# A change to a kernel

A Trainium2 kernel in raw Bass. Each change is traced through the code before it is run; then its result is given, and at the end why.

## The reference

~~~python
import numpy as np
import jax
import jax.numpy as jnp
def _softmax(x, axis=-1):
    return jax.nn.softmax(x, axis=axis)
def _gelu(x):
    return jax.nn.gelu(x, approximate=True)
def _silu(x):
    return jax.nn.silu(x)
def _sigmoid(x):
    return jax.nn.sigmoid(x)
def _layernorm(x, axis=-1, eps=1e-05):
    m = jnp.mean(x, axis=axis, keepdims=True)
    v = jnp.var(x, axis=axis, keepdims=True)
    return (x - m) / jnp.sqrt(v + eps)
def _scatter_add(tgt, idx, src, axis=0):
    return tgt.at[idx].add(src)
def _segment_sum(src, seg, n):
    return jax.ops.segment_sum(src, seg, n)
kernel_name = 'mk_sandwich_d1_jaxref_r4_96e569'
def setup_inputs(seed: int=0):
    np.random.seed(seed)
    _w = jnp.asarray
    def _L0_attn_setup():
        import jax, jax.numpy as jnp
        import numpy as np
        import math
        FRAME_SIZE = 144
        GAMMA = 0.5
        NUM_HEADS = 32
        def rotate_half(x):
            x1, x2 = jnp.split(x, 2, axis=-1)
            return jnp.concatenate([-x2, x1], axis=-1)
        def apply_rope(x, freqs):
            return x * jnp.cos(freqs) + rotate_half(x) * jnp.sin(freqs)
        def rope_freqs(length, dim):
            theta = 10000.0 ** (-jnp.arange(0, dim, 2, dtype=jnp.float32) / dim)
            f = jnp.arange(length, dtype=jnp.float32)[:, None] * theta[None, :]
            return jnp.concatenate([f, f], axis=-1)
        key = jax.random.key(seed)
        ks = jax.random.split(key, 9)
        B, T, C = (2, 512, 512)
        s = 0.02
        return {'hidden_states': jax.random.normal(ks[0], (B, T, C), jnp.float32), 'Wq': jax.random.normal(ks[1], (C, C), jnp.float32) * s, 'bq': jnp.zeros((C,), jnp.float32), 'Wk': jax.random.normal(ks[2], (C, C), jnp.float32) * s, 'bk': jnp.zeros((C,), jnp.float32), 'Wv': jax.random.normal(ks[3], (C, C), jnp.float32) * s, 'bv': jnp.zeros((C,), jnp.float32), 'Wo': jax.random.normal(ks[4], (C, C), jnp.float32) * s, 'bo': jnp.zeros((C,), jnp.float32)}
    _L0_attn_in = _L0_attn_setup()
    def _L0_ffn_setup():
        import jax, jax.numpy as jnp
        import numpy as np
        HIDDEN = 512
        INTER = 1408
        B, S = (2, 512)
        def _ternary(key, shape):
            return jax.random.randint(key, shape, -1, 2).astype(jnp.float32)
        key = jax.random.key(seed)
        ks = jax.random.split(key, 7)
        x = jax.random.normal(ks[0], (B, S, HIDDEN), dtype=jnp.float32)
        gate_w = _ternary(ks[1], (INTER, HIDDEN))
        up_w = _ternary(ks[2], (INTER, HIDDEN))
        down_w = _ternary(ks[3], (HIDDEN, INTER))
        gate_s = jax.random.uniform(ks[4], (INTER,), minval=0.01, maxval=0.1, dtype=jnp.float32)
        up_s = jax.random.uniform(ks[5], (INTER,), minval=0.01, maxval=0.1, dtype=jnp.float32)
        down_s = jax.random.uniform(ks[6], (HIDDEN,), minval=0.01, maxval=0.1, dtype=jnp.float32)
        return {'x': x, 'gate_w': gate_w, 'up_w': up_w, 'down_w': down_w, 'gate_s': gate_s, 'up_s': up_s, 'down_s': down_s}
    _L0_ffn_in = _L0_ffn_setup()
    _d = {'L0_attn_hidden_states': _L0_attn_in['hidden_states'], 'L0_attn_Wq': _L0_attn_in['Wq'], 'L0_attn_bq': _L0_attn_in['bq'], 'L0_attn_Wk': _L0_attn_in['Wk'], 'L0_attn_bk': _L0_attn_in['bk'], 'L0_attn_Wv': _L0_attn_in['Wv'], 'L0_attn_bv': _L0_attn_in['bv'], 'L0_attn_Wo': _L0_attn_in['Wo'], 'L0_attn_bo': _L0_attn_in['bo'], 'L0_ffn_gate_w': _L0_ffn_in['gate_w'], 'L0_ffn_up_w': _L0_ffn_in['up_w'], 'L0_ffn_down_w': _L0_ffn_in['down_w'], 'L0_ffn_gate_s': _L0_ffn_in['gate_s'], 'L0_ffn_up_s': _L0_ffn_in['up_s'], 'L0_ffn_down_s': _L0_ffn_in['down_s']}
    _x0 = _d['L0_attn_hidden_states']
    _d['L0_attn_hidden_states'] = jax.random.normal(jax.random.fold_in(jax.random.key(seed), 1), (16, 512, 512), dtype=_x0.dtype)
    del _x0
    return _d
def reference(L0_attn_hidden_states, L0_attn_Wq, L0_attn_bq, L0_attn_Wk, L0_attn_bk, L0_attn_Wv, L0_attn_bv, L0_attn_Wo, L0_attn_bo, L0_ffn_gate_w, L0_ffn_up_w, L0_ffn_down_w, L0_ffn_gate_s, L0_ffn_up_s, L0_ffn_down_s):
    def _L0_attn_ref(hidden_states, Wq, bq, Wk, bk, Wv, bv, Wo, bo):
        import jax, jax.numpy as jnp
        import numpy as np
        import math
        FRAME_SIZE = 144
        GAMMA = 0.5
        NUM_HEADS = 32
        def rotate_half(x):
            x1, x2 = jnp.split(x, 2, axis=-1)
            return jnp.concatenate([-x2, x1], axis=-1)
        def apply_rope(x, freqs):
            return x * jnp.cos(freqs) + rotate_half(x) * jnp.sin(freqs)
        def rope_freqs(length, dim):
            theta = 10000.0 ** (-jnp.arange(0, dim, 2, dtype=jnp.float32) / dim)
            f = jnp.arange(length, dtype=jnp.float32)[:, None] * theta[None, :]
            return jnp.concatenate([f, f], axis=-1)
        B, T, C = hidden_states.shape
        H = NUM_HEADS
        dh = C // H
        def split_heads(x):
            return x.reshape(B, T, H, dh).transpose(0, 2, 1, 3)
        q = split_heads(hidden_states @ Wq.T + bq)
        k = split_heads(hidden_states @ Wk.T + bk)
        v = split_heads(hidden_states @ Wv.T + bv)
        freqs_abs = rope_freqs(T, dh)[None, None]
        q = apply_rope(q, freqs_abs)
        k = apply_rope(k, freqs_abs)
        temporal_ids = jnp.floor((jnp.arange(T) // FRAME_SIZE).astype(jnp.float32) * GAMMA).astype(jnp.int32)
        n_temp = int(math.floor((T - 1) // FRAME_SIZE * GAMMA)) + 1
        freqs_temp = rope_freqs(n_temp, dh)[temporal_ids][None, None]
        q = apply_rope(q, freqs_temp)
        k = apply_rope(k, freqs_temp)
        scores = jnp.einsum('bhqd,bhkd->bhqk', q, k) / math.sqrt(dh)
        causal = jnp.tril(jnp.ones((T, T), dtype=bool))
        scores = jnp.where(causal[None, None], scores, -jnp.inf)
        weights = jax.nn.softmax(scores, axis=-1)
        out = jnp.einsum('bhqk,bhkd->bhqd', weights, v)
        out = out.transpose(0, 2, 1, 3).reshape(B, T, H * dh)
        return out @ Wo.T + bo
    def _L0_ffn_ref(x, gate_w, up_w, down_w, gate_s, up_s, down_s):
        import jax, jax.numpy as jnp
        import numpy as np
        HIDDEN = 512
        INTER = 1408
        B, S = (2, 512)
        def _ternary(key, shape):
            return jax.random.randint(key, shape, -1, 2).astype(jnp.float32)
        b, s, h = x.shape
        xf = x.reshape(b * s, h)
        g = jnp.einsum('th,ih->ti', xf, gate_w) * gate_s
        u = jnp.einsum('th,ih->ti', xf, up_w) * up_s
        hdn = jax.nn.silu(g) * u
        out = jnp.einsum('ti,hi->th', hdn, down_w) * down_s
        return out.reshape(b, s, -1)
    x = L0_attn_hidden_states
    x = x + _layernorm(_L0_attn_ref(_layernorm(x, axis=-1), L0_attn_Wq, L0_attn_bq, L0_attn_Wk, L0_attn_bk, L0_attn_Wv, L0_attn_bv, L0_attn_Wo, L0_attn_bo), axis=-1)
    x = x + _layernorm(_L0_ffn_ref(_layernorm(x, axis=-1), L0_ffn_gate_w, L0_ffn_up_w, L0_ffn_down_w, L0_ffn_gate_s, L0_ffn_up_s, L0_ffn_down_s), axis=-1)
    return x
_drawn_inputs = setup_inputs
def setup_inputs(seed=0):
    import zlib
    import numpy as np
    out = dict(_drawn_inputs(seed))
    spreads = {'L0_attn_bq': (0.0, 0.8),
     'L0_attn_bk': (0.0, 0.8),
     'L0_attn_bv': (0.0, 0.1),
     'L0_attn_bo': (0.0, 0.1)}
    factors = {}
    for name, (base, spread) in spreads.items():
        noise = np.random.default_rng([zlib.crc32(name.encode()), seed]).standard_normal(out[name].shape)
        drawn = base * np.exp(spread * noise) if base else spread * noise
        out[name] = jnp.asarray(drawn.astype(out[name].dtype))
    for name, factor in factors.items():
        out[name] = (out[name] * factor).astype(out[name].dtype)
    return out
~~~

## The kernel

This version passes the check below. Parts that the changes do not touch are left out, as marked.

~~~python
from contextlib import ExitStack
import numpy as np
import concourse.bass as bass
from concourse import mybir
F32 = mybir.dt.float32
F16 = mybir.dt.float16
I32 = mybir.dt.int32
ALU = mybir.AluOpType
ACT = mybir.ActivationFunctionType
AX = mybir.AxisListType
RMAX = bass.bass_isa.ReduceOp.max
P = 128
NB, T, C = 16, 512, 512
H, DH = 32, 16
NT = T // P
NC = C // P
INTER = 1408
# ... lines 18 to 21 left out
NG = H // HG
SLOT = 64
SHIFT_UNIT = 32768.0
NU = 5
def held(engine, value):
    return value if isinstance(value, int) else engine.to_reg(value)
def wait_if_any(engine, semaphore, value):
    if not isinstance(value, int) or value > 0:
        engine.wait_ge(semaphore, value)
SCALE_STEPS = 4
def power_of_two_scales(dve, nc, link, largest_all, power, scale, unscale, reduced):
    dve.wait_ge(reduced, 1)
    link(nc.vector.tensor_scalar(power, largest_all, 2.0 ** -60, 2.0 ** 60, ALU.max, ALU.min))
    link(nc.vector.tensor_scalar(power.bitcast(I32), power.bitcast(I32), EXPONENT_BITS, None, ALU.bitwise_and))
    link(nc.vector.reciprocal(scale, power))
# ... lines 37 to 43 stand in the diff
            return ctx.enter_context(nc.sbuf_tensor(name, shape, dt))
        def pb(name, shape, dt=F32):
            return ctx.enter_context(nc.psum_tensor(name, shape, dt))
        def sem(name):
            return ctx.enter_context(nc.semaphore(name))
        W = NC * C // 2
        shared = sb("shared", [P, 3 * NC * INTER])
        def part(first, words):
            return shared[:, first:first + words]
        out_hi = sb("out_hi", [P, NC, C], F16)
        out_lo = sb("out_lo", [P, NC, C], F16)
        w_hi = [part(n * W, W).bitcast(F16).rearrange("p (c o) -> p c o", c=NC) for n in range(3)] + [out_hi]
        w_lo = [part((3 + n) * W, W).bitcast(F16).rearrange("p (c o) -> p c o", c=NC) for n in range(3)] + [out_lo]
        xn = part(6 * W, NT * C).rearrange("p (t c) -> p t c", t=NT)
        xT_hi = part(8 * W, NC * T).bitcast(F16).rearrange("p (i c t) -> p i c t", i=2, c=NC)
        xT_lo = part(10 * W, NC * T).bitcast(F16).rearrange("p (i c t) -> p i c t", i=2, c=NC)
        biased = part(12 * W, 2 * T).rearrange("p (b t) -> p b t", b=2)
        turned = part(12 * W + 2 * T, T)
        roped = part(12 * W + 3 * T, 2 * T).rearrange("p (b t) -> p b t", b=2)
        half = part(12 * W + 5 * T, 2 * T).bitcast(F16).rearrange("p (b h t) -> p b h t", b=2, h=2)
        cos_sb = part(12 * W + 7 * T, T)
        sin_sb = part(12 * W + 8 * T, T)
# ... lines 66 to 70 left out
        ident16 = sb("ident16", [P, P], F16)
        causal = sb("causal", [P, T])
        neg_half = sb("neg_half", [P, NT])
        largest = sb("largest", [P, 8])
        largest_all = sb("largest_all", [P, 4])
# ... lines 76 to 80 left out
        xr = sb("xr", [P, NT, C])
        aT_hi = sb("aT_hi", [P, NC + 2, T], F16)
        aT_lo = sb("aT_lo", [P, NC + 2, T], F16)
        qT = sb("qT", [P, NC, 4, T], F16)
        kT = sb("kT", [P, NC, 4, T], F16)
# ... lines 86 to 91 left out
        shift = sb("shift", [P, NT, 2, 2, 2], F16)
        shift_rows = sb("shift_rows", [P, 2, T], F16)
        oT = sb("oT", [P, T])
        averaged = sb("averaged", [P, T])
        spread = sb("spread", [P, T])
# ... lines 97 to 114 left out
        xb16 = xb[:, :, :].bitcast(F16)
        NP = 24
        PIECE = 3 * NC * INTER // NP
        FIRST_PASS = 1
        SCALES_IN = FIRST_PASS + NP // 4
        SECOND_PASS = SCALES_IN + 1
        REST_IN = SECOND_PASS + NP // 4
        raw_piece = sb("raw_piece", [P, PIECE])
        split_piece = sb("split_piece", [P, 2, PIECE], F16)
        scales = sb("scales", [P, 2, NI])
        down_row = sb("down_row", [P, C])
        f_largest_pieces = sb("f_largest_pieces", [P, 3, NP // 3])
        f_largest = sb("f_largest", [P, 5])
        f_largest_all = sb("f_largest_all", [P, 5])
        f_power = sb("f_power", [P, 4])
        f_scale = sb("f_scale", [P, 4])
        f_unscale = sb("f_unscale", [P, 4])
        gate_scale = sb("gate_scale", [P, NI])
# ... lines 133 to 139 stand in the diff
        down_hi, down_lo = [part(k * G, G).bitcast(F16).rearrange("p (b c) -> p b c", b=NI) for k in (4, 5)]
        early, late = [probs[:, b, :, :, :].rearrange("p u j t -> p (u j t)") for b in range(2)]
        f_xn = early[:, 0:NT * C].rearrange("p (t c) -> p t c", t=NT)
        f_xT = early[:, NT * C:2 * NT * C].bitcast(F16).rearrange("p (h c t) -> p h c t", h=2, c=NC)
# ... lines 144 to 162 left out
        piece_in = sem("piece_in")
        piece_max = sem("piece_max")
        piece_hi = sem("piece_hi")
        piece_lo = sem("piece_lo")
        piece_rest = sem("piece_rest")
        piece_out = sem("piece_out")
        f_weights_in = sem("f_weights_in")
        f_tables_in = sem("f_tables_in")
# ... lines 171 to 177 stand in the diff
        f_xr_in = sem("f_xr_in")
        out_done = sem("out_done")
# ... lines 180 to 200 left out
        pads_out = sem("pads_out")
        weights_hi = sem("weights_hi")
# ... lines 203 to 208 stand in the diff
        x_in = sem("x_in")
        xr_in = sem("xr_in")
        x1_out = sem("x1_out")
# ... lines 212 to 214 left out
        offset_ready = sem("offset_ready")
        xn_ready = sem("xn_ready")
        xT_full = sem("xT_full")
# ... lines 218 to 226 left out
        qk_lo = sem("qk_lo")
        slots_out = sem("slots_out")
        q_in = sem("q_in")
        k_in = sem("k_in")
        v_full = sem("v_full")
# ... lines 232 to 259 left out
        x1_ready = sem("x1_ready")
# ... lines 261 to 271 left out
        V_OR_OUT = (("v", 1, 0), ("v", 2, 0), ("v", 3, 0), ("v", 0, 1), ("out", 0, -1), ("out", 1, -1), ("out", 2, -1),
                    ("out", 3, -1))
        TURNED = (("x", 2, 1), ("x", 3, 1), None, None, ("x", 0, 2), None, ("x", 1, 2), None)
# ... lines 275 to 296 left out
        USE_AT = {(kind, n): k for k, ((kind, n, _), _) in enumerate(BANK_USES)}
        def bank_of(kind, n):
            return BANK_USES[USE_AT[kind, n]][1]
        FREED_BY = {"qk": ((cosine_done, 8),), "v": ((v_read, NC),), "out": ((out_read, NT),),
                    "s": ((shift_read, NG),), "av": ((oT_ready, NG),), "x": ((xT_ready, NC),)}
        def exists(i):
            return not isinstance(i, int) or 0 <= i < NB
        def in_turn(kind, seq):
            return exists(seq) and not (kind == "x" and isinstance(seq, int) and seq == 0)
        def wait_for_bank(pe, i, kind, n):
            at = USE_AT[kind, n]
            bank = BANK_USES[at][1]
            for back in range(1, 2 * len(BANK_USES)):
                (was, m, owner), used = BANK_USES[(at - back) % len(BANK_USES)]
                seq = i + (at - back) // len(BANK_USES) + owner
                if used == bank and i + (at - back) // len(BANK_USES) >= -1 and in_turn(was, seq):
                    for semaphore, per in FREED_BY[was]:
                        pe.wait_ge(semaphore, per * seq + m + 1)
# ... lines 315 to 321 stand in the diff
            return k if off == 0 and 0 <= k < NP else None
        block = ctx.enter_context(nc.Block())
        @block.sync
        def _(sp):
            sp.dma_start(xn[:, :, :], x[0, :, :, :]).then_inc(x_in, 16)
# ... lines 327 to 332 left out
            sp.dma_start(xr[:, :, :], x[0, :, :, :]).then_inc(xr_in, 16)
            sp.dma_start(scales[:, 0, :], gate_s).then_inc(f_tables_in, 16)
            sp.dma_start(scales[:, 1, :], up_s).then_inc(f_tables_in, 16)
            sp.dma_start(down_row[:, :], down_s).then_inc(f_tables_in, 16)
            sp.wait_ge(padding, 4)
            for n in range(2):
# ... lines 339 to 344 stand in the diff
                halved, fetched = held(sp, 8 * i + n + 1), held(sp, 32 * (NC * i + ct))
                sp.wait_ge(qk_lo, halved)
                wait_if_any(sp, k_in if which else q_in, fetched)
                rows = slots[which, :, DH:SLOT, :].rearrange("jp (e d s) t -> e jp d (s t)", e=2, s=3)
                both_at, high_at = ((slice(0, 2 * T), slice(2 * T, 3 * T)), (slice(T, 3 * T), slice(0, T)))[which]
                for e in range(2):
                    part = slice(64 * e, 64 * e + 64)
                    sp.dma_start(rows[e][:, :, both_at], half[part, b, :, :]).then_inc(slots_out, 16)
                    sp.dma_start(rows[e][:, :, high_at], half[part, b, 0, :]).then_inc(slots_out, 16)
            def fetch_slots(i, n):
                ct, which = divmod(n, 2)
                dst, arrived = ((qT, q_in), (kT, k_in))[which]
                sp.wait_ge(slots_out, 64 * (8 * i + n + 1))
                if isinstance(i, int) and i == 0 and n < 2:
                    sp.wait_ge(pads_out, 64)
                for j in range(2):
                    sp.dma_start(dst[SLOT * j:SLOT * (j + 1), ct, :, :],
                                 slots[which, 4 * j:4 * j + 4, ROWS_OF[j], :].rearrange("p r t -> r p t")).then_inc(arrived, 16)
# ... lines 363 to 369 left out
            def send_weighed(i, g):
# ... lines 371 to 373 left out
                sp.dma_start(weighed[g // 2, g % 2, :, :], oT[:, :]).then_inc(weighed_out, 16)
            def fetch_sums(i, c):
# ... lines 376 to 378 left out
                heads = weighed[c, :, :, :].rearrange("g (h r) t -> (g h) r t", r=32)
                sp.dma_start(sums[:, :], heads[:, DH, :].rearrange("h (a k) -> h a k", k=8 * T // P)).then_inc(sums_in, 16)
            def send_recips(i, c):
# ... lines 382 to 384 left out
                sp.dma_start(recips[c], sums[:, :]).then_inc(recips_out, 16)
            def fetch_weighed(i, c):
                consumed = held(sp, NC * i + c)
                sp.wait_ge(recips_out, 16 * (NC * i + c + 1))
                wait_if_any(sp, aT_ready, consumed)
                heads = weighed[c, :, :, :].rearrange("g (h r) t -> (g h) r t", r=32)
# ... lines 391 to 416 stand in the diff
                    n, owner = QUERIES_KEYS[g - 1]
                    owner += (g - 1) // NG
                    if u == 4 and exists(i + (g - 1) // NG):
                        send_weighed(i + (g - 1) // NG, (g - 1) % NG)
                    if u == 1 and exists(i + owner):
                        send_slots(i + owner, n)
                    if u == 1 and g in SUMS_AT:
                        c, of = SUMS_AT[g]
                        if exists(i + of):
                            fetch_sums(i + of, c)
                    if u == 1 and g in FETCHED:
                        c, of = FETCHED[g]
                        if exists(i + of):
                            send_recips(i + of, c)
                    if u == 2 and exists(i + (g + 1) // NG):
                        place_shift(i + (g + 1) // NG, (g + 1) % NG)
                    if u == 3 and exists(i + owner):
                        fetch_slots(i + owner, n)
                    if u == 3 and g in FETCHED:
# ... lines 436 to 459 stand in the diff
                    sp.dma_start(f_xn[:, :, :], x1[i + 1, :, :, :]).then_inc(f_x_in, 16)
# ... lines 461 to 464 left out
                sp.dma_start(f_xr[:, :, :], x1[i, :, :, :]).then_inc(f_xr_in, 16)
            for i in range(-1, NB):
                body(i)
            sp.wait_ge(x1_out, 16)
            sp.wait_ge(av_full, NG * NB - 1)
            sp.dma_start(f_xn[:, :, :], x1[0, :, :, :]).then_inc(f_x_in, 16)
# ... lines 471 to 476 left out
            sp.wait_ge(x1_ready, NT * (NB - 1))
            sp.dma_start(x1[NB - 2, :, :, :], xr[:, :, :]).then_inc(x1_out, 16)
            sp.wait_ge(x1_out, 16 * (NB - 1))
            sp.dma_start(xr[:, :, :], x[NB - 1, :, :, :]).then_inc(xr_in, 16)
            sp.wait_ge(av_full, NG * NB)
            ffn_sequence(0, False)
            sp.wait_ge(x1_ready, NT * NB)
            sp.dma_start(x1[NB - 1, :, :, :], xr[:, :, :]).then_inc(x1_out, 16)
            sp.wait_ge(x1_out, 16 * NB)
# ... lines 486 to 492 left out
        def _(pool):
# ... lines 494 to 515 left out
            def turn(i, n, before):
                b = n % 2
                pool.wait_ge(*before)
# ... lines 519 to 550 left out
            def average(i, c):
                pool.wait_ge(averaged_in, 32 * (NC * i + c + 1))
                nc.gpsimd.tensor_tensor(averaged[:, :], averaged[:, :], spread[:, :], ALU.mult).then_inc(averaged_done, 1)
                return averaged_done, NC * i + c + 1
            def residual(i, t):
                if t == 0:
                    pool.wait_ge(xr_in, 16 * (i + 1))
                pool.wait_ge(projected_normed, NT * i + t + 1)
                nc.gpsimd.tensor_tensor(xr[:, t, :], xr[:, t, :], y[:, t, :], ALU.add).then_inc(x1_ready, 1)
                return x1_ready, NT * i + t + 1
            def body(i, before=None):
                for s in range(NS):
                    g, u = divmod(s, NU)
                    n, owner = QUERIES_KEYS[g]
                    ahead, due = divmod(s + AHEAD - NU, NS)
                    if u == 0 and exists(i + ahead):
                        before = shift_of_maxima(i + ahead, due // NU)
                    if u == 0 and exists(i + (g - 1) // NG):
                        before = mask(i + (g - 1) // NG, (g - 1) % NG, 3)
                    if u == 2 and exists(i + owner):
                        turn(i + owner, n, before)
                        before = add_turned(i + owner, n)
                    if u == 1 and g in AVERAGED:
                        c, of = AVERAGED[g]
                        if exists(i + of):
                            before = average(i + of, c)
# ... lines 577 to 591 stand in the diff
                    if s == ROOT1_AT and exists(i - 2):
                        before = inverse_root(i - 2, var1_ready, var1[:, :], rstd1[:, :], rstd1_ready,
                                              minus_mean1[:, :], offset1[:, :], offset1_ready)
                    if exists(i - 2):
                        for t in RESIDUAL_AT.get(s, ()):
# ... lines 597 to 608 stand in the diff
            mask(NB - 1, NG - 1, 3)
            inverse_root(NB - 2, var1_ready, var1[:, :], rstd1[:, :], rstd1_ready, minus_mean1[:, :], offset1[:, :],
# ... lines 611 to 627 left out
        def _(act):
            def high_of_x(i, c, bank):
                act.wait_ge(xT_full, NC * i + c + 1)
# ... lines 631 to 637 left out
            def read_v(i, ct):
                act.wait_ge(v_full, NC * i + ct + 1)
# ... lines 640 to 642 left out
            def normalise_x(i, t):
                if t == 0:
                    act.wait_ge(offset_ready, i + 1)
                nc.scalar.activation(xn[:, t, :], xn[:, t, :], ACT.Identity, bias=offset[:, t:t + 1],
# ... lines 647 to 652 left out
            def add_bias(i, n):
                ct, which = divmod(n, 2)
# ... lines 655 to 657 left out
            def high_of_roped(i, n):
                if isinstance(i, int) and i == 0 and n < 2:
                    act.wait_ge(pads_out, 64)
                wait_if_any(act, slots_out, 64 * (8 * i + n - 1))
# ... lines 662 to 677 left out
            def body(i):
                for s in range(NS):
                    g, u = divmod(s, NU)
                    n, owner = QUERIES_KEYS[g]
                    if u == 2:
                        if exists(i + (g + 1) // NG):
                            read_shift(i + (g + 1) // NG, (g + 1) % NG)
                        if exists(i + owner):
                            add_bias(i + owner, n)
                    if u == 0:
                        kind, ct, of = V_OR_OUT[g - 1]
                        of += (g - 1) // NG
                        if kind == "v" and exists(i + of):
                            read_v(i + of, ct)
                    if u == 3:
                        if exists(i + (g - 1) // NG):
                            read_weighed(i + (g - 1) // NG, (g - 1) % NG)
                        if TURNED[g]:
                            kind, c, of = TURNED[g]
                            if in_turn(kind, i + of):
                                high_of_x(i + of, c, bank_of(kind, c))
                    if exists(i):
                        exponential(i, g, u)
                    if u == 4 and exists(i + owner):
                        high_of_roped(i + owner, n)
                    if u == 3 and g in AVERAGED:
                        c, of = AVERAGED[g]
                        if exists(i + of):
                            high_of_attention(i + of, c)
                    if exists(i + 2):
                        for t in NORMALISE_AT.get(s, ()):
                            normalise_x(i + 2, t)
# ... lines 710 to 721 stand in the diff
                act.wait_ge(piece_in, 16 * (NP + m + 1))
# ... lines 723 to 733 stand in the diff
                    nc.scalar.activation(f_xT_hi[:, c, :], gu[:, X_BANK[c], :], ACT.Copy).then_inc(f_hiT_done, 1)
            def ffn_sequence(i, last):
# ... lines 736 to 763 left out
            body(-1)
            act.wait_ge(setup_done, 4)
            for i in range(NB):
                body(i)
# ... lines 768 to 777 left out
        def _(dve):
# ... lines 779 to 783 left out
            def largest_weight(n):
                dve.wait_ge(weights_in[n], 16)
                nc.vector.tensor_reduce(largest[:, n:n + 1], staged[:, n, :, :], AX.XY, ALU.max,
                                        apply_absolute_value=True)
            def scale_weights():
                dve.wait_ge(tables_in, 64)
                setup(nc.vector.tensor_reduce(largest[:, 4:8], bias_columns_sb[:, :, :], AX.X, ALU.max,
                                              apply_absolute_value=True))
# ... lines 792 to 797 stand in the diff
                nc.vector.tensor_scalar(exp_scale[:, :], unscale[:, 0:1], unscale[:, 1:2], DH ** -0.5,
                                        ALU.mult, ALU.mult)
# ... lines 800 to 813 left out
            def statistics_of_x(i, t):
                arrived = held(dve, 16 * (i + 1))
                dve.wait_ge(consts, 7)
                dve.wait_ge(x_in, arrived)
                nc.vector.bn_stats(stats[:, t, :], xn[:, t, :]).then_inc(ln1_step, 1)
# ... lines 819 to 838 left out
            def cosine(i, n):
                ct, which = divmod(n, 2)
                wait_if_any(dve, qk_lo, 8 * i + n - 1)
# ... lines 842 to 844 left out
            def low_of_roped(i, n):
                dve.wait_ge(qk_hi, 8 * i + n + 1)
                nc.vector.tensor_tensor(half[:, n % 2, 1, :], roped[:, n % 2, :], half[:, n % 2, 0, :],
                                        ALU.subtract).then_inc(qk_lo, 1)
            def maxima(i, n):
                g, u = divmod(n, NU)
# ... lines 851 to 855 left out
                for pair, qt, at in QUERIES_OF_UNIT[u]:
                    for j in range(2):
                        scores = mx[:, 2 * (n % 2) + j, at:at + P * (qt + 1)]
                        last = nc.vector.tensor_tensor_reduce(
                            out=scores, in0=scores, in1=causal[:, T - P * (qt + 1):T], scale=1.0, scalar=-3e38,
                            op0=ALU.add, op1=ALU.max, accum_out=row_max[:, g % 2, qt, pair, j:j + 1])
                last.then_inc(mx_read, 1)
            def bias_of_projected(i, t):
                dve.wait_ge(out_full, NT * i + t + 1)
                if t == 0:
                    wait_if_any(dve, x1_ready, NT * i)
# ... lines 867 to 879 left out
            def body(i):
                for s in range(NS):
                    g, u = divmod(s, NU)
                    if u == 0:
                        kind, n, owner = V_OR_OUT[g - 1]
                        owner += (g - 1) // NG
                        if kind == "out" and exists(i + owner):
# ... lines 887 to 891 left out
                    if u == 4 and TURNED[g]:
                        kind, c, owner = TURNED[g]
                        if in_turn(kind, i + owner):
                            low_of_x(i + owner, c, bank_of(kind, c))
                    ahead, n = divmod(s + AHEAD, NS)
# ... lines 897 to 916 left out
                    m = piece_at(i, s, PIECE_MAX, FIRST_PASS)
                    if m is not None:
                        largest_of_piece(m)
                    m = piece_at(i, s, PIECE_LO, SECOND_PASS)
                    if m is not None:
# ... lines 922 to 935 stand in the diff
                            statistics_of_projected(i + of, t)
# ... lines 937 to 943 left out
            def largest_of_piece(m):
                n, k = divmod(m, NP // 3)
                dve.wait_ge(piece_in, 16 * (m + 1))
                nc.vector.tensor_reduce(f_largest_pieces[:, n, k:k + 1], raw_piece[:, :], AX.X, ALU.max,
                                        apply_absolute_value=True).then_inc(piece_max, 1)
            def collect_largest():
                dve.wait_ge(f_tables_in, 48)
                dve.wait_ge(piece_max, NP)
# ... lines 952 to 960 stand in the diff
                ffn_setup(nc.vector.tensor_scalar(bound, bound, f_largest_all[:, 1:2], f_largest_all[:, 4:5], ALU.mult, ALU.mult))
                ffn_setup(nc.vector.tensor_scalar(bound, bound, float(C), 2.0 ** -60, ALU.mult, ALU.max))
# ... lines 963 to 969 left out
                nc.vector.tensor_scalar(down_row[:, :], down_row[:, :], f_unscale[:, 2:3], f_unscale[:, 3:4], ALU.mult,
                                        ALU.mult).then_inc(f_setup_done, 1)
# ... lines 972 to 977 stand in the diff
                dve.wait_ge(f_x_in, 16 * (i + 1))
# ... lines 979 to 993 left out
            def finish(i, part):
                if part == 0:
# ... lines 996 to 999 left out
                elif part == 1:
# ... lines 1001 to 1004 left out
                elif part == 2:
# ... lines 1006 to 1011 left out
                elif part == 3:
# ... lines 1013 to 1076 left out
            body(-1)
            dve.wait_ge(setup_done, 4)
            for i in range(NB):
                body(i)
# ... lines 1081 to 1095 left out
        def _(pe):
# ... lines 1097 to 1148 left out
            def turn_x(i, c, bank):
# ... lines 1150 to 1153 left out
                last.then_inc(xT_full, 1)
# ... lines 1155 to 1168 left out
            def project_v(i, ct, owner, part):
# ... lines 1170 to 1179 left out
                if part == 1:
                    last.then_inc(v_full, 1)
            def project_out(i, t, owner, part):
# ... lines 1183 to 1185 left out
                if t == 0:
                    pe.wait_ge(aT_ready, NC * seq + 2 * part + 2)
# ... lines 1188 to 1193 left out
            def body(i):
                for s in range(NS):
                    g, u = divmod(s, NU)
                    ahead, n = divmod(s + AHEAD, NS)
                    if exists(i + ahead):
                        maxima(i + ahead, n)
                    if exists(i):
                        transposed_scores(i, s)
                    n, owner = QUERIES_KEYS[g]
                    if u == 1 and exists(i + (g + 1) // NG):
                        turn_shift(i + (g + 1) // NG, (g + 1) % NG)
                    if u < 2 and exists(i + owner):
                        project_queries_keys(i, n, owner, u)
                    if u == 2:
                        if exists(i + (g - 1) // NG):
                            weigh(i + (g - 1) // NG, (g - 1) % NG)
                        if TURNED[g]:
                            kind, c, owner = TURNED[g]
                            if in_turn(kind, i + owner):
                                wait_for_bank(pe, i, kind, c)
                                turn_x(i + owner, c, bank_of(kind, c))
                    if u >= 3:
                        kind, n, owner = V_OR_OUT[g]
                        if exists(i + owner):
                            (project_v if kind == "v" else project_out)(i, n, owner, u - 3)
# ... lines 1219 to 1279 left out
            pe.wait_ge(f_setup_done, 2)
            pe.wait_ge(f_weights_in, 48)
            any_rest = pe.alloc_register("any_rest")
            pe.reg_load(any_rest, has_rest[0:1, 0:1].bitcast(I32))
# ... lines 1284 to 1302 left out
def by_tile(a):
    halves = a.reshape(a.shape[:-1] + (NC, 4, 2, 2, DH // 2))
    return np.ascontiguousarray(np.moveaxis(halves, (-4, -3, -2), (-2, -3, -4)).reshape(a.shape))
def by_partition(a, tiles):
    return np.ascontiguousarray(a.reshape(tiles, P, -1).transpose(1, 0, 2))
def kernel(**inputs):
# ... lines 1309 to 1313 left out
    for n in "qkvo":
# ... lines 1315 to 1317 left out
        if n == "o":
            arrays[f"b{n}"] = np.ascontiguousarray(np.broadcast_to(b, (P, C)))
# ... lines 1320 to 1323 left out
    arrays["gateT"] = by_partition(get["ffn_gate_w"].T, NC)
    arrays["upT"] = by_partition(get["ffn_up_w"].T, NC)
    arrays["downT"] = by_partition(get["ffn_down_w"].T, NI)
    arrays["gate_s"] = np.ascontiguousarray(get["ffn_gate_s"].reshape(NI, P).T)
    arrays["up_s"] = np.ascontiguousarray(get["ffn_up_s"].reshape(NI, P).T)
    arrays["down_s"] = np.ascontiguousarray(np.broadcast_to(get["ffn_down_s"], (P, C)))
    nc = bacc.Bacc("TRN2", target_bir_lowering=False, num_devices=1)
    ap = {n: nc.dram_tensor(n, a.shape, mybir.dt.from_np(a.dtype), kind="ExternalInput").ap() for n, a in arrays.items()}
    x1 = nc.dram_tensor("x1", (NB, P, NT, C), F32, kind="Internal").ap()
    out = nc.dram_tensor("out", (NB, P, NT, C), F32, kind="ExternalOutput").ap()
# ... lines 1334 to 1341 stand in the diff
~~~

## The check

Each version is built for the chip and then run in the instruction-level simulator with its race detector on. The run must end, and the outputs must be finite and agree with the reference within bounds. A version can fail by a data race, a semaphore race, a deadlock, NaN or inf, wrong values, a read of memory that it has not written, or a refusal by the build. The simulator fills memory that was never written with NaN and refuses most reads of bytes that still belong to an earlier tile.

## Change 1, to the kernel above

~~~diff
--- before.py
+++ after.py
@@ -37,7 +37,7 @@
     link(nc.vector.tensor_scalar(scale, scale, 4.0, None, ALU.mult))
     link(nc.vector.tensor_scalar(unscale, power, 0.25, None, ALU.mult))
 def sandwich(nc, x, wT, bias_row, bias_columns, rope_cos, rope_sin, gateT, upT, downT, gate_s, up_s, down_s, slots, weighed,
-             recips, halves, x1, out):
+             recips, tops, f_tops, f_rests, halves, x1, out):
     ctx = ExitStack()
     with ctx:
         def sb(name, shape, dt=F32):
@@ -133,7 +133,6 @@
         up_scale = sb("up_scale", [P, NI])
         rest_pieces = sb("rest_pieces", [P, 3, NP // 3])
         rest = sb("rest", [P, 3])
-        rest_all = sb("rest_all", [P, 3])
         has_rest = sb("has_rest", [P, 1])
         G = NC * INTER // 2
         gate_hi, gate_lo, up_hi, up_lo = [part(k * G, G).bitcast(F16).rearrange("p (c i) -> p c i", c=NC) for k in range(4)]
@@ -171,7 +170,10 @@
         f_largest_ready = sem("f_largest_ready")
         f_largest_reduced = sem("f_largest_reduced")
         rest_ready = sem("rest_ready")
-        rest_reduced = sem("rest_reduced")
+        f_largest_out = sem("f_largest_out")
+        f_largest_in = sem("f_largest_in")
+        rest_out = sem("rest_out")
+        rest_in = sem("rest_in")
         f_setup_step = sem("f_setup_step")
         f_setup_done = sem("f_setup_done")
         f_x_in = sem("f_x_in")
@@ -203,6 +205,8 @@
         tables_in = sem("tables_in")
         consts = sem("consts")
         largest_ready = sem("largest_ready")
+        largest_out = sem("largest_out")
+        largest_in = sem("largest_in")
         largest_reduced = sem("largest_reduced")
         setup_step = sem("setup_step")
         setup_done = sem("setup_done")
@@ -315,7 +319,7 @@
                     return
         X_BANK = [(2 * ((NI - 2) % 2) + c) % 4 for c in range(NC)]
         raws = [w.rearrange("p c i -> p (c i)") for w in (gateT, upT, downT)]
-        PIECE_LOAD, PIECE_MAX, PIECE_HI, PIECE_LO, PIECE_OUT, PIECE_REST = 2, 8, 6, 8, 9, 11
+        PIECE_LOAD, PIECE_MAX, PIECE_HI, PIECE_LO, PIECE_OUT, PIECE_REST = 4, 8, 9, 13, 14, 18
         def piece_at(i, s, offset, first_body):
             at = s - offset
             k, off = divmod(NS * (i - first_body) + at, 2 * NU)
@@ -339,6 +343,10 @@
                 for first in (0, SLOT):
                     sp.dma_start(slots[n, :, first:first + DH, :].rearrange("jp r t -> r jp t"),
                                  half[0:DH, n, 0:1, :].broadcast_to([DH, 8, T])).then_inc(pads_out, 16)
+            sp.wait_ge(largest_ready, 1)
+            sp.dma_start(tops, largest[:, 0:4]).then_inc(largest_out, 16)
+            sp.wait_ge(largest_out, 16)
+            sp.dma_start(spread[:, :], tops.rearrange("(o p) n -> o (p n)", o=1).broadcast_to([P, 4 * P])).then_inc(largest_in, 16)
             def send_slots(i, n):
                 ct, which = divmod(n, 2)
                 b = n % 2
@@ -391,26 +399,6 @@
                 of_head = recips[c].rearrange("(h o a) k -> h o (a k)", h=8, o=1)
                 sp.dma_start(spread[:, :], of_head.broadcast_to([8, DH, T])).then_inc(averaged_in, 16)
                 sp.dma_start(averaged[:, :], heads[:, 0:DH, :]).then_inc(averaged_in, 16)
-            def load_piece(m):
-                n, k = divmod(m % NP, NP // 3)
-                if m < NP:
-                    wait_if_any(sp, piece_max, m)
-                else:
-                    sp.wait_ge(piece_max, NP)
-                    wait_if_any(sp, piece_rest, m - NP)
-                sp.dma_start(raw_piece[:, :], raws[n][:, PIECE * k:PIECE * (k + 1)]).then_inc(piece_in, 16)
-            def store_piece(m):
-                n, k = divmod(m, NP // 3)
-                sp.wait_ge(piece_lo, m + 1)
-                sp.dma_start(halves[n, :, :, PIECE * k:PIECE * (k + 1)], split_piece[:, :, :]).then_inc(piece_out, 16)
-            def load_ffn_weights():
-                sp.wait_ge(piece_out, 16 * NP)
-                sp.wait_ge(v_full, NC * NB)
-                sp.wait_ge(qk_lo, 8 * NB)
-                sp.wait_ge(slots_out, 64 * 8 * NB)
-                for n in range(3):
-                    sp.dma_start(part(2 * n * G, 2 * G).bitcast(F16).rearrange("p (h e) -> p h e", h=2),
-                                 halves[n]).then_inc(f_weights_in, 16)
             def body(i):
                 for s in range(NS):
                     g, u = divmod(s, NU)
@@ -436,24 +424,6 @@
                         c, of = FETCHED[g]
                         if exists(i + of):
                             fetch_weighed(i + of, c)
-                    for first_body, pass_at in ((FIRST_PASS, 0), (SECOND_PASS, NP)):
-                        m = piece_at(i, s, PIECE_LOAD, first_body)
-                        if m is not None:
-                            load_piece(pass_at + m)
-                    m = piece_at(i, s, PIECE_OUT, SECOND_PASS)
-                    if m is not None:
-                        store_piece(m)
-                    if i == NB - 1 and s == 18:
-                        load_ffn_weights()
-                    if s == 9 and exists(i + 2):
-                        sp.wait_ge(xT_full, NC * (i + 2))
-                        sp.dma_start(xn[:, :, :], x[i + 2, :, :, :]).then_inc(x_in, 16)
-                    if s == 14 and exists(i - 2):
-                        sp.wait_ge(x1_ready, NT * (i - 1))
-                        sp.dma_start(x1[i - 2, :, :, :], xr[:, :, :]).then_inc(x1_out, 16)
-                    if s == 19 and exists(i - 2) and exists(i - 1):
-                        sp.wait_ge(x1_out, 16 * (i - 1))
-                        sp.dma_start(xr[:, :, :], x[i - 1, :, :, :]).then_inc(xr_in, 16)
             def ffn_sequence(i, last):
                 if not last:
                     sp.wait_ge(f_xT_full, NC * (i + 1))
@@ -577,15 +547,6 @@
                     if u == 4 and exists(i):
                         for m in range(3):
                             before = mask(i, g, m)
-                    if i == SCALES_IN and s == 14:
-                        pool.wait_ge(f_largest_ready, 1)
-                        nc.gpsimd.partition_all_reduce(f_largest_all[:, 0:5], f_largest[:, 0:5], P, RMAX).then_inc(
-                            f_largest_reduced, 1)
-                        before = f_largest_reduced, 1
-                    if i == REST_IN and s == 24:
-                        pool.wait_ge(rest_ready, 1)
-                        nc.gpsimd.partition_all_reduce(rest_all[:, :], rest[:, :], P, RMAX).then_inc(rest_reduced, 1)
-                        before = rest_reduced, 1
                     if s == ROOT_AT and exists(i + 2):
                         before = inverse_root(i + 2, var_ready, var[:, :], rstd[:, :], rstd_ready,
                                               minus_mean[:, :], offset[:, :], offset_ready)
@@ -597,12 +558,10 @@
                             before = residual(i - 2, t)
             inverse_root(0, var_ready, var[:, :], rstd[:, :], rstd_ready,
                                               minus_mean[:, :], offset[:, :], offset_ready)
-            pool.wait_ge(largest_ready, 1)
-            nc.gpsimd.partition_all_reduce(largest_all[:, :], largest[:, 0:4], P, RMAX).then_inc(largest_reduced, 1)
             def ffn_root(i, ready, v, out, done):
                 pool.wait_ge(ready, i + 1)
                 nc.gpsimd.tensor_tensor(out, v, neg_half[:, :], ALU.pow).then_inc(done, 1)
-            body(-1, (largest_reduced, 1))
+            body(-1, (offset_ready, 1))
             body(0, (roped_done, 6))
             for i in range(1, NB):
                 body(i)
@@ -710,12 +669,61 @@
                     if exists(i - 2):
                         for t in NORMALISE1_AT.get(s, ()):
                             normalise_projected(i - 2, t)
-                    m = piece_at(i, s, PIECE_REST, SECOND_PASS)
-                    if m is not None:
-                        rest_of_piece(m)
+                    if s == 9 and exists(i + 2):
+                        act.wait_ge(xT_full, NC * (i + 2))
+                        act.dma_start(xn[:, :, :], x[i + 2, :, :, :]).then_inc(x_in, 16)
+                    if s == 15 and exists(i - 2):
+                        act.wait_ge(x1_ready, NT * (i - 1))
+                        act.dma_start(x1[i - 2, :, :, :], xr[:, :, :]).then_inc(x1_out, 16)
+                    if s == 24 and exists(i - 2) and exists(i - 1):
+                        act.wait_ge(x1_out, 16 * (i - 1))
+                        act.dma_start(xr[:, :, :], x[i - 1, :, :, :]).then_inc(xr_in, 16)
                     m = piece_at(i, s, PIECE_HI, SECOND_PASS)
                     if m is not None:
                         high_of_piece(m)
+                    m = piece_at(i, s, PIECE_OUT, SECOND_PASS)
+                    if m is not None:
+                        store_piece(m)
+                    for first_body, pass_at in ((FIRST_PASS, 0), (SECOND_PASS, NP)):
+                        m = piece_at(i, s, PIECE_LOAD, first_body)
+                        if m is not None:
+                            load_piece(pass_at + m)
+                    if i == SCALES_IN and s == 14:
+                        act.wait_ge(f_largest_ready, 1)
+                        act.dma_start(f_tops, f_largest[:, :]).then_inc(f_largest_out, 16)
+                    if i == SCALES_IN and s == 19:
+                        act.wait_ge(f_largest_out, 16)
+                        act.dma_start(raw_piece[:, 0:5 * P], f_tops.rearrange("(o p) n -> o (p n)", o=1).broadcast_to(
+                            [P, 5 * P])).then_inc(f_largest_in, 16)
+                    if i == REST_IN and s == 26:
+                        act.wait_ge(rest_ready, 1)
+                        act.dma_start(f_rests, rest[:, :]).then_inc(rest_out, 16)
+                    if i == REST_IN and s == 31:
+                        act.wait_ge(rest_out, 16)
+                        act.dma_start(raw_piece[:, 0:3 * P], f_rests.rearrange("(o p) n -> o (p n)", o=1).broadcast_to(
+                            [P, 3 * P])).then_inc(rest_in, 16)
+                    if i == NB - 1 and s in (19, 21, 24):
+                        load_ffn_weights((19, 21, 24).index(s))
+            def load_piece(m):
+                n, k = divmod(m % NP, NP // 3)
+                if m < NP:
+                    wait_if_any(act, piece_max, m)
+                else:
+                    act.wait_ge(piece_max, NP)
+                    wait_if_any(act, piece_lo, m - NP)
+                act.dma_start(raw_piece[:, :], raws[n][:, PIECE * k:PIECE * (k + 1)]).then_inc(piece_in, 16)
+            def store_piece(m):
+                n, k = divmod(m, NP // 3)
+                act.wait_ge(piece_lo, m + 1)
+                act.dma_start(halves[n, :, :, PIECE * k:PIECE * (k + 1)], split_piece[:, :, :]).then_inc(piece_out, 16)
+            def load_ffn_weights(n):
+                if n == 0:
+                    act.wait_ge(piece_out, 16 * NP)
+                    act.wait_ge(v_full, NC * NB)
+                    act.wait_ge(qk_lo, 8 * NB)
+                    act.wait_ge(slots_out, 64 * 8 * NB)
+                act.dma_start(part(2 * n * G, 2 * G).bitcast(F16).rearrange("p (h e) -> p h e", h=2),
+                              halves[n]).then_inc(f_weights_in, 16)
             def high_of_piece(m):
                 n = m // (NP // 3)
                 act.wait_ge(f_setup_done, 1)
@@ -723,11 +731,6 @@
                 wait_if_any(act, piece_out, 16 * m)
                 nc.scalar.activation(split_piece[:, 0, :], raw_piece[:, :], ACT.Copy,
                                      scale=f_scale[:, n:n + 1]).then_inc(piece_hi, 1)
-            def rest_of_piece(m):
-                n, k = divmod(m, NP // 3)
-                act.wait_ge(piece_lo, m + 1)
-                nc.scalar.activation(raw_piece[:, :], split_piece[:, 1, :], ACT.Abs,
-                                     accum_out=rest_pieces[:, n, k:k + 1]).then_inc(piece_rest, 1)
             def ffn_high_of_x(i, channel_tiles):
                 for c in channel_tiles:
                     act.wait_ge(f_xT_full, NC * i + c + 1)
@@ -792,6 +795,9 @@
                 setup(nc.vector.tensor_scalar(largest[:, 4:8], largest[:, 4:8], 1.0 / C, None, ALU.mult))
                 nc.vector.tensor_tensor(largest[:, 0:4], largest[:, 0:4], largest[:, 4:8],
                                         ALU.max).then_inc(largest_ready, 1)
+                dve.wait_ge(largest_in, 16)
+                nc.vector.tensor_reduce(largest_all[:, :], spread[:, :].rearrange("p (q n) -> p n q", n=4), AX.X,
+                                        ALU.max).then_inc(largest_reduced, 1)
                 power_of_two_scales(dve, nc, setup, largest_all[:, :], power[:, :], scale[:, :],
                                     unscale[:, :], largest_reduced)
                 assert steps[0] > SCALES_AT
@@ -922,14 +928,19 @@
                         low_of_piece(m)
                     if i == SCALES_IN and s == 12:
                         collect_largest()
-                    if i == SCALES_IN and s == 32:
+                    m = piece_at(i, s, PIECE_REST, SECOND_PASS)
+                    if m is not None:
+                        rest_of_piece(m)
+                    if i == SCALES_IN and s == 28:
                         scale_ffn_weights()
-                    if i == REST_IN and s == 16:
+                    if i == SCALES_IN and s == 33:
+                        scale_hidden()
+                    if i == REST_IN and s == 24:
                         dve.wait_ge(piece_rest, NP)
                         nc.vector.tensor_reduce(rest[:, :], rest_pieces[:, :, :], AX.X, ALU.max).then_inc(rest_ready, 1)
                     if i == REST_IN and s == 36:
-                        dve.wait_ge(rest_reduced, 1)
-                        nc.vector.tensor_reduce(has_rest[:, :], rest_all[:, :], AX.X, ALU.max).then_inc(f_setup_done, 1)
+                        dve.wait_ge(rest_in, 16)
+                        nc.vector.tensor_reduce(has_rest[:, :], raw_piece[:, 0:3 * P], AX.X, ALU.max).then_inc(f_setup_done, 1)
                     if s in STATISTICS1_AT:
                         t, of = STATISTICS1_AT[s]
                         if exists(i + of):
@@ -952,9 +963,18 @@
                 nc.vector.tensor_reduce(f_largest[:, 3:4], scales[:, 0, :], AX.X, ALU.max, apply_absolute_value=True)
                 nc.vector.tensor_reduce(f_largest[:, 4:5], scales[:, 1, :], AX.X, ALU.max, apply_absolute_value=True)
                 nc.vector.tensor_reduce(f_largest[:, 0:3], f_largest_pieces[:, :, :], AX.X, ALU.max).then_inc(f_largest_ready, 1)
+            def rest_of_piece(m):
+                n, k = divmod(m, NP // 3)
+                dve.wait_ge(piece_lo, m + 1)
+                nc.vector.tensor_reduce(rest_pieces[:, n, k:k + 1], split_piece[:, 1, :], AX.X, ALU.max,
+                                        apply_absolute_value=True).then_inc(piece_rest, 1)
             def scale_ffn_weights():
+                dve.wait_ge(f_largest_in, 16)
+                nc.vector.tensor_reduce(f_largest_all[:, :], raw_piece[:, 0:5 * P].rearrange("p (q n) -> p n q", n=5), AX.X,
+                                        ALU.max).then_inc(f_largest_reduced, 1)
                 power_of_two_scales(dve, nc, ffn_setup, f_largest_all[:, 0:3], f_power[:, 0:3], f_scale[:, 0:3],
                                     f_unscale[:, 0:3], f_largest_reduced)
+            def scale_hidden():
                 bound = f_power[:, 3:4]
                 ffn_setup(nc.vector.tensor_scalar(bound, f_largest_all[:, 0:1], f_largest_all[:, 3:4], float(C), ALU.mult,
                                                   ALU.mult))
@@ -972,6 +992,7 @@
             def low_of_piece(m):
                 n = m // (NP // 3)
                 dve.wait_ge(piece_hi, m + 1)
+                wait_if_any(dve, piece_rest, m)
                 nc.vector.scalar_tensor_tensor(split_piece[:, 1, :], raw_piece[:, :], f_scale[:, n:n + 1], split_piece[:, 0, :],
                                                ALU.mult, ALU.subtract).then_inc(piece_lo, 1)
             def ffn_variance_of_x(i):
@@ -1334,8 +1355,12 @@
     slots = nc.dram_tensor("slots", (2, 8, SLOT + DH, T), F16, kind="Internal").ap()
     weighed = nc.dram_tensor("weighed", (NC, 2, P, T), F32, kind="Internal").ap()
     recips = nc.dram_tensor("recips", (NC, P, 8 * T // P), F32, kind="Internal").ap()
+    tops = nc.dram_tensor("tops", (P, 4), F32, kind="Internal").ap()
+    f_tops = nc.dram_tensor("f_tops", (P, 5), F32, kind="Internal").ap()
+    f_rests = nc.dram_tensor("f_rests", (P, 3), F32, kind="Internal").ap()
     halves = nc.dram_tensor("halves", (3, P, 2, NC * INTER), F16, kind="Internal").ap()
     sandwich(nc, ap["x"], [ap[f"w{n}T"] for n in "qkvo"], ap["bo"], ap["bias_columns"], ap["rope_cos"], ap["rope_sin"],
-             ap["gateT"], ap["upT"], ap["downT"], ap["gate_s"], ap["up_s"], ap["down_s"], slots, weighed, recips, halves, x1, out)
+             ap["gateT"], ap["upT"], ap["downT"], ap["gate_s"], ap["up_s"], ap["down_s"], slots, weighed,
+             recips, tops, f_tops, f_rests, halves, x1, out)
     r = run_bass_kernel_spmd(nc, [arrays], core_ids=[0])
     return r.results[0]["out"].transpose(0, 2, 1, 3).reshape(NB, T, C)
~~~

### Trace

1. The hunks, in the diff's order.
 - Signature: gains DRAM tensors `tops`, `f_tops`, `f_rests`.
 - SBUF: `rest_all` goes.
 - Semaphores: `rest_reduced` goes. `f_largest_out/in`, `rest_out/in` and `largest_out/in` come.
 - `PIECE_*` offsets become 4, 8, 9, 13, 14, 18.
 - SP setup: `largest` to `tops`, then a broadcast into `spread`.
 - SP: piece loads and stores, FFN weight loads, the `xn` load, the `x1` store and the `xr` load leave.
 - Pool: three `partition_all_reduce` calls leave; `body(-1, ...)` takes `(offset_ready, 1)`.
 - ACT receives the moved DMAs and two broadcasts into `raw_piece`; `rest_of_piece` leaves it.
 - DVE: reduces of `spread` and `raw_piece`, `rest_of_piece`, `scale_hidden`, and a new `piece_rest` wait in `low_of_piece`.
 - Host: three DRAM tensors are added and passed.

2. Shapes. `tops.rearrange("(o p) n -> o (p n)")` is [1, 512], broadcast to [128, 512]; `spread` is [P, 512]. Element 4q+n is column n of partition q, and `"p (q n) -> p n q", n=4` reduces over q into [P, 4]. For f_tops, 5*128 = 640, and PIECE = 3*4*1408/24 = 704, so it fits; rests need 384. Argument order in the call matches the signature: `recips, tops, f_tops, f_rests, halves, x1, out`. The operands are SBUF for VectorE and DRAM/SBUF for DMA, all legal.

3. Setup: can DVE and SP wait on each other? DVE increments `largest_ready`, then waits `largest_in` 16. SP waits `largest_ready`, stores, waits `largest_out`, and broadcasts. SP's earlier wait is `padding` 4, whose producer is left out. On Pool, the old code ran `inverse_root(0, ...)` before the all-reduce that DVE needed, so any Pool padding placed before it does not depend on scaling. The printed lines show no cycle. DVE then waits `largest_reduced` inside `power_of_two_scales`, which covers the same-engine read-after-write that the Trainium skill's Vector page says needs a semaphore.

4. Is `spread` overwritten too early? `fetch_weighed(0, c)` writes it only after `recips_out`, which follows weighed results computed from the scaled weights, and those scales come after the reduce. Ordered.

5. Pool's `before`. The last Pool work before `body(-1)` is now `inverse_root(0)`, whose last semaphore argument is `offset_ready`, so (offset_ready, 1) names the right instruction. The removed reduces inside the body leave `before` naming the preceding mask or other op, which is again the last one issued.

6. First pass by hand. V_OR_OUT has 8 entries, so NG = 8 and NS = 40. Piece m loads at global step 44+10m and is reduced at 48+10m (piece 0: body 1, steps 4 and 8; piece 23: body 6, steps 34 and 38). The load waits `piece_max` ≥ m, so one DMA is in flight. Collecting at body 7 step 12 waits `piece_max` 24, then raises `f_largest_ready`. ACT stores at 14 and broadcasts at 19 after `f_largest_out`. `raw_piece`'s last reader precedes `f_largest_ready` on DVE. DVE reduces at 28 after `f_largest_in`. All five columns of `f_largest` are written by that queue before the increment.

7. Could the second pass's first load overwrite the top values while DVE reduces them? `load_piece(24)` in body 8 step 4 waits only `piece_max` 24, already met. So the order must come from elsewhere. DVE's reduce is in body 7 step 28. `exponential(8, ...)` on ACT precedes the load, and it uses PE's scores of that step. PE issues `maxima` first in each step, into `mx` slots `2 * (n % 2)`, reused two units later, so PE must follow DVE's `mx_read` of about two steps before, which lies well past step 28 of body 7. `high_of_roped` in the same step also follows a DVE cosine. The individual waits are partly left out, but the double buffer implies the order.

8. Second pass by hand. Piece 0: load step 4 of body 8, high 9, low 13, out 14, load of piece 1 also 14, rest 18, high of piece 1 at 19, low of piece 1 at 23. In step 14 ACT first runs `store_piece(0)` (piece_lo ≥ 1), then `load_piece(25)`, waiting `piece_lo` ≥ 25-24 = 1. So `raw_piece` is free: low waited for high. High of piece 1 waits `piece_in` 16*26 and `piece_out` 16, so the half `split_piece[:, 0]` is free of low 0 and of the store. Low of piece 1 waits `piece_rest` 1, so `split_piece[:, 1]` is read; the store is covered through `piece_hi`. Middle piece 12 repeats this at +120. Last piece 23: load at 234, rest at 248, which is body 14 step 8.

9. Does ACT at step 14 hang on DVE step 13? DVE's low there needs only `piece_hi` from ACT step 9, and its other step-13 work depends on ACT no later than that step. No cycle.

10. Rest reduction: DVE body 14 step 24 waits `piece_rest` 24; ACT stores at 26, broadcasts at 31; DVE step 36 waits `rest_in` and reduces 384 words. `raw_piece`'s last reader, low 23, is earlier on DVE. A max of absolute values replaces a sum for a zero test: equivalent. `f_setup_done` still reaches 2.

11. `scale_hidden` at step 33 follows step 28, chained by `ffn_setup`; its increment precedes high at body 8 step 9. `f_largest_all` is not rewritten between.

12. Moved x traffic. `xn` at step 9 waits `xT_full` NC*(i+2); PE turns ("x",3,1) at step 7, before. At i = -1 the count is 4, x 0 being turned ahead of the body. `x1` at step 15 waits x1_ready NT*(i-1); i = 2 gives 4. A deadlock would follow from `normalise_projected(i - 2, ...)` later than step 15 on ACT. NORMALISE1_AT is left out, but the old SP code expected the store by 14 and reloaded `xr` at 19, and nothing printed places a normalise later. At step 24 `x1_out` 16*(i-1) is met by the store just made, and `xr_in` reaches 16*i for sequence i-1. SP's tail rests on semaphore values, not on its own queue order: x1_ready NT*15 follows `xr_in`, and the last x1_out counts are unchanged.

13. FFN weights: last body, steps 19, 21, 24, same four waits before the first DMA, the others after it on the same sequencer. Slots for sequence 15 were reachable by SP before step 18. f_weights_in is awaited only at its full 48.

14. Weighing: the riskiest new access is the body 8 reload of `raw_piece` with no direct wait on DVE's broadcast reduce; the `mx` double-buffer chain through PE to ACT closes it. The unseen ACT schedule at step 15 and the `padding` producer leave some doubt. The forecast is a pass.

Verdict before the run: it passes the check (chance of passing: 82 in 100).

### Result

The version passed the check. It also gave the right result on a Trainium2 chip.

## Why change 1 passed

A near version produced NaN or inf:

~~~text
NonfiniteError: f_tops has 32768 nan elements, 40%
~~~

From that version to this one (the hunks that bear on the fault; one other is left out):

~~~diff
--- before.py
+++ after.py
@@ -691,16 +691,16 @@
                     if i == SCALES_IN and s == 14:
                         act.wait_ge(f_largest_ready, 1)
-                        act.dma_start(f_tops[0], f_largest[:, :]).then_inc(f_largest_out, 16)
+                        act.dma_start(f_tops, f_largest[:, :]).then_inc(f_largest_out, 16)
                     if i == SCALES_IN and s == 19:
                         act.wait_ge(f_largest_out, 16)
-                        act.dma_start(raw_piece[:, 0:5 * P], f_tops[0].rearrange("(o p) n -> o (p n)", o=1).broadcast_to(
+                        act.dma_start(raw_piece[:, 0:5 * P], f_tops.rearrange("(o p) n -> o (p n)", o=1).broadcast_to(
                             [P, 5 * P])).then_inc(f_largest_in, 16)
                     if i == REST_IN and s == 26:
                         act.wait_ge(rest_ready, 1)
-                        act.dma_start(f_tops[1, :, 0:3], rest[:, :]).then_inc(rest_out, 16)
+                        act.dma_start(f_rests, rest[:, :]).then_inc(rest_out, 16)
                     if i == REST_IN and s == 31:
                         act.wait_ge(rest_out, 16)
-                        act.dma_start(raw_piece[:, 0:5 * P], f_tops[1].rearrange("(o p) n -> o (p n)", o=1).broadcast_to(
-                            [P, 5 * P])).then_inc(rest_in, 16)
+                        act.dma_start(raw_piece[:, 0:3 * P], f_rests.rearrange("(o p) n -> o (p n)", o=1).broadcast_to(
+                            [P, 3 * P])).then_inc(rest_in, 16)
                     if i == NB - 1 and s in (19, 21, 24):
                         load_ffn_weights((19, 21, 24).index(s))
@@ -941,6 +941,5 @@
                     if i == REST_IN and s == 36:
                         dve.wait_ge(rest_in, 16)
-                        rests = raw_piece[:, 0:5 * P].rearrange("p (q n) -> p n q", n=5)[:, 0:3, :]
-                        nc.vector.tensor_reduce(has_rest[:, :], rests, AX.XY, ALU.max).then_inc(f_setup_done, 1)
+                        nc.vector.tensor_reduce(has_rest[:, :], raw_piece[:, 0:3 * P], AX.X, ALU.max).then_inc(f_setup_done, 1)
                     if s in STATISTICS1_AT:
                         t, of = STATISTICS1_AT[s]
@@ -1358,9 +1357,10 @@
     recips = nc.dram_tensor("recips", (NC, P, 8 * T // P), F32, kind="Internal").ap()
     tops = nc.dram_tensor("tops", (P, 4), F32, kind="Internal").ap()
-    f_tops = nc.dram_tensor("f_tops", (2, P, 5), F32, kind="Internal").ap()
+    f_tops = nc.dram_tensor("f_tops", (P, 5), F32, kind="Internal").ap()
+    f_rests = nc.dram_tensor("f_rests", (P, 3), F32, kind="Internal").ap()
     halves = nc.dram_tensor("halves", (3, P, 2, NC * INTER), F16, kind="Internal").ap()
     sandwich(nc, ap["x"], [ap[f"w{n}T"] for n in "qkvo"], ap["bo"], ap["bias_columns"], ap["rope_cos"], ap["rope_sin"],
              ap["gateT"], ap["upT"], ap["downT"], ap["gate_s"], ap["up_s"], ap["down_s"], slots, weighed,
-             recips, tops, f_tops, halves, x1, out)
+             recips, tops, f_tops, f_rests, halves, x1, out)
     r = run_bass_kernel_spmd(nc, [arrays], core_ids=[0])
     return r.results[0]["out"].transpose(0, 2, 1, 3).reshape(NB, T, C)
~~~

The break could most easily have come in the round trip through DRAM, where every broadcast word must already be written. In this version `f_rests` has shape `(P, 3)` and `act.dma_start(f_rests, rest[:, :])` fills all 384 words. After `rest_out` 16, the broadcast into `raw_piece[:, 0:3 * P]` reads exactly those. `f_tops`, `(P, 5)`, is likewise filled from `f_largest[:, :]`.

The near version gave `f_tops` shape `(2, P, 5)` and stored `rest` with `f_tops[1, :, 0:3]`, but broadcast all of `f_tops[1]`. Columns 3 and 4 of that slot were never written. That is 2 × 128 = 256 of 640 words; over 128 partitions, 32768 of 81920, or 40%, matching the message. The later slice `[:, 0:3, :]` skipped those columns, but the DMA read them first. The rule, from the check's text, is that never-written memory holds NaN.

The other exposed place is `load_piece(24)`, which waits only `piece_max` 24, already met. Printed lines order it after the DVE reduce of `raw_piece` only indirectly, through score units and through `high_of_roped`, with some waits left out; the passing race-detector run agrees, and the chip result was right.

The trace in hindsight. The forecast was right. Steps 2, 6 and 10 decided it: the broadcasts are 512, 640 and 384 words, each within its buffer. Step 6 accounts for the writers of all five `f_largest` columns; step 10 gives 384 words without saying that `rest[:, :]` fills `f_rests` completely, the point the near version broke.



Step 7 rested partly on left-out waits. Step 12 guessed at `NORMALISE1_AT`, and step 3 left the `padding` producer open. The run settles that these cause no deadlock or detected race in the simulator; one correct chip run adds the right result there, not a proof of every ordering.

To carry over. When an on-chip reduction is replaced by a store to DRAM and a broadcast back, check that the store fills every word the broadcast reads, even words a later slice ignores.
